# A change to a kernel

A Trainium2 kernel in raw Bass for eight cores. Each change is traced through the code before it is run; then its result is given, and at the end why.

## The inputs

The reference program's inputs, by name, type and shape, before any split over the cores:

~~~text
L0_attn_x: float32 [8, 2048, 2048]
L0_attn_Wi: float32 [128, 2048]
L0_attn_Wo: float32 [2048, 128]
L0_attn_A_log: float32 [128, 16]
L0_attn_Wb: float32 [16, 128]
L0_attn_Wc: float32 [16, 128]
L0_attn_Wdt: float32 [128, 128]
L0_attn_b_dt: float32 [128]
L0_attn_Wg: float32 [128, 2048]
L0_ffn_w_norm: float32 [2048]
L0_ffn_w_gv: float32 [16384, 2048]
L0_ffn_w_out: float32 [2048, 8192]
~~~

## The kernel

This version passes the check below. Parts that the changes do not touch are left out, as marked.

~~~python
import contextlib
import numpy as np
import concourse.bass as bass
import concourse.mybir as mybir
from concourse.bass_utils import run_bass_kernel_spmd
F32 = mybir.dt.float32
BF16 = mybir.dt.bfloat16
FP8 = mybir.dt.float8e4
FP16 = mybir.dt.float16
ALU = mybir.AluOpType
AF = mybir.ActivationFunctionType
AX = mybir.AxisListType
S = 2048
D = 2048
NSC = 128
KST = 16
H = 8192
TS = 512
NTS = S // TS
DC = D // 128
HC = H // 128
NT = S // 128
EPS = 1e-5
QB = 127.0
MAGIC = 12582912.0
RING = 4
NX = 4
NSTEP = NTS * KST
NHALF = 5
NU = 3
NO = 4
NW = 3
NSET = 2 * HC
GATE, VAL = 1, 0
PB, PD, PC, PA = range(4)
CH = (("P1", PA, "A11", "B11", True), ("P7", PD, "S3", "T3", True),
# ... lines 37 to 39 left out
AOP = {"A11": 0, "A12": 1, "A22": 2, "S1": 3, "S2": 4, "S3": 5, "S4": 6}
SUM, SSQ, MU, MU2, VAR, SD, RS, V1, V2, SD2, RI, GM, HM, RH, SR, SUMB = range(16)
def n_sign(jp, h, i):
    p = (0, 2, 1, 3)[i] if jp == 0 else i
    return 4 * (2 * jp + (h == VAL)) + p + 1
def n_wsum(jp, h, name):
    return 4 * (2 * jp + (h == VAL)) + {"S3": 1, "S1": 2, "S2": 3, "S4": 4}[name]
def n_prod(n, name):
    order = ("P1", "P2", "P7", "P6", "P4", "P3", "P5") if n == 0 else tuple(c[0] for c in CH)
    return 7 * n + order.index(name) + 1
def n_snap(n, name):
    return 4 * n + ("p1", "p7", "u2", "u4").index(name) + 1
def n_gate(n, v):
    return 2 * (n // 2) + v + 1
def front_loads():
    seq = [("wi",), ("wg",)] + [("xq", 0, c) for c in range(4)] + [("wo",)]
    g = [0]
    def act(n=1):
        for _ in range(n):
            if g[0] < 2 * HC - 2:
                seq.append(("act", g[0]))
                g[0] += 1
    def dve(keep=False):
        if g[0] < 2 * HC - (0 if keep else 2):
            seq.append(("keep" if keep else "dve", g[0]))
            g[0] += 1
    act(2)
    for t in range(NSTEP + 22):
        q, k = divmod(t, KST)
        if t < NSTEP and q + 1 < NTS and k in (1, 3, 5, 7):
            seq.append(("xq", q + 1, (k - 1) // 2))
        act(2 if t < NSTEP and t % 4 == 3 else 1)
        if t >= NSTEP + 8:
            dve()
    for _ in range(NTS):
        dve()
        act()
    while g[0] < 2 * HC - 2:
        act()
        dve()
    dve(True)
    dve(True)
    return seq
def half_loads():
    seq, o = [], 0
    for n in range(NSET):
        jp, s = divmod(n, 4)
        if n == 0:
            seq += [("gv", 0, VAL, i) for i in (0, 2, 1, 3)]
        for i in range(4):
            if s in (0, 2) or jp == HC // 2 - 1:
                if o < 4 * HC:
                    seq.append(("out", o))
                    o += 1
            elif jp + 1 < HC // 2:
                seq.append(("gv", jp + 1, GATE if s == 1 else VAL, i))
    return seq
G_TILES = [(j, h) for j in range(2, HC) for h in (1, 0)] + [(0, 0), (1, 0), (0, 1), (1, 1)]
def build_program():
    nc = bass.Bass("TRN2", target_bir_lowering=False)
    st = contextlib.ExitStack()
    def din(name, shape):
        return nc.dram_tensor(name, shape, F32, kind="ExternalInput").ap()
    xq = din("xq", [NTS, 4, 128, 4 * TS])
    xn = din("xn", [NT, 128, D])
    wiT = din("wiT", [128, DC * NSC])
    wgT = din("wgT", [128, DC * NSC])
    wdtT = din("wdtT", [NSC, NSC])
    wbT = din("wbT", [NSC, KST])
    wcT = din("wcT", [NSC, KST])
    woT = din("woT", [NSC, D])
    alog = din("alog", [NSC, KST])
    bdt = din("bdt", [NSC, 1])
    wnrep = din("wnrep", [128, D])
    wgvt = din("wgvt", [HC, 2, 128, DC * 128])
    woutT = din("woutT", [HC, 128, D])
    out = nc.dram_tensor("out", [NT, 128, D], F32, kind="ExternalOutput").ap()
    u_sp = nc.dram_tensor("u_sp", [NT, HC // 2, 128, 256], F32, kind="Internal").ap()
    y_sp = nc.dram_tensor("y_sp", [NSC, S], F32, kind="Internal").ap()
    wo_sp = nc.dram_tensor("wo_sp", [NSC, D], BF16, kind="Internal").ap()
    qo_sp = nc.dram_tensor("qo_sp", [HC, 128, D // 2], BF16, kind="Internal").ap()
    def sb(stack, name, shape, dt, side="left"):
        return stack.enter_context(nc.sbuf_tensor(name, shape, dt, side=side))
    def ps(stack, name, shape, dt=F32):
        return stack.enter_context(nc.psum_tensor(name, shape, dt))
    onesf = sb(st, "onesf", [128, 128], F32)
    identf = sb(st, "identf", [128, 128], F32)
    identb = sb(st, "identb", [128, 128], BF16)
    magn = sb(st, "magn", [128, 1], F32)
    magp = sb(st, "magp", [128, 1], F32)
    epsc = sb(st, "epsc", [128, 1], F32)
# ... lines 131 to 198 left out
    py = ps(pA, "py", [NSC, TS])
# ... lines 200 to 205 left out
    def sem(name):
        return st.enter_context(nc.semaphore(name))
# ... lines 208 to 243 left out
    FL = front_loads()
    FM = {what[:2] if what[0] in ("act", "dve", "keep") else what: m
          for m, what in enumerate(FL)}
    R0 = -(len(FL) - 2) % RING
    def rslot(m):
        return (R0 + m) % RING
    def rturn(m):
        return (m - (rslot(m) - R0) % RING) // RING + 1
    HL = half_loads()
    HM_ = {what: m for m, what in enumerate(HL)}
    def hslot(m):
        return (4 + m) % NHALF
    def hturn(m):
        return (m - (hslot(m) - 4) % NHALF) // NHALF + 1
    def hap(m):
        return ring[:, hslot(m) * 1024:(hslot(m) + 1) * 1024]
    def col(kind, i, n=1):
        return st1[:, kind * NT + i:kind * NT + i + n]
    def half(buf, q):
        return buf[:, (q % 2) * TS:(q % 2 + 1) * TS]
    def akb(t):
        return ak[:, (t % 3) * TS:(t % 3 + 1) * TS]
    def rs(i):
        return res[:, (i % NX) * D:(i % NX + 1) * D]
    def qbi(i):
        return qb[:, (i % 2) * D:(i % 2 + 1) * D]
    xbf = q1[:].bitcast(BF16)
    def xb(q, c):
        return xbf[:, (q * DC + 4 * c) * TS:(q * DC + 4 * c + 4) * TS]
    T_OF = (Ta, Tb)
    def bop(p, name):
        B = lambda kh, q: q1[:, ((2 * p + q) * DC + 8 * kh) * TS:
                             ((2 * p + q) * DC + 8 * kh + 8) * TS]
        if name[0] == "T" and name != "T4":
            i = int(name[1]) - 1
            return T_OF[p][:, i * 8 * TS:(i + 1) * 8 * TS]
        return {"B11": B(0, 0), "B12": B(0, 1), "T4": B(0, 1), "B21": B(1, 0),
                "B22": B(1, 1)}[name]
    def n_T(p, name):
        return 4 * p + {"T3": 1, "T1": 2, "T2": 3, "T4": 4}[name]
    def aop(jp, h, name):
        c = ((2 * jp + (h == VAL)) % NW * 7 + AOP[name]) * 1024
        return wop[:, c:c + 1024]
    def wsrc(jp, h, i):
        return wgvt[2 * jp + i // 2, h][:, (i % 2) * 1024:(i % 2 + 1) * 1024]
    def osrc(i):
        return woutT[i // 2][:, (i % 2) * 1024:(i % 2 + 1) * 1024]
    def n_wfree(jp, h):
        if h == GATE:
            return n_prod(4 * (jp - 2) + 3, "P5") if jp >= 2 else 0
        return n_prod(4 * (jp - 1) + 2, "P5") if jp >= 1 else 0
    def bank(h, b):
        c = ((0 if h == GATE else 4) + b) * TS
        return pvg[:, c:c + TS]
    def bank2(h, b):
        c = ((0 if h == GATE else 4) + b) * TS
        return pvg[:, c:c + 2 * TS]
    def snap_of(i):
        return sn[:, i * TS:(i + 1) * TS]
    def two(buf, v):
        return buf[:, 2 * v * TS:(2 * v + 2) * TS]
    def ubm(m):
        return ub[:, (m % NU) * 2 * TS:(m % NU + 1) * 2 * TS]
    def four(ap):
        return ap.rearrange("p (j t w) -> p j t w", j=2, t=4)
    def quarter(n, v):
        return 2 * ((n // 2) % 2) + v
# ... lines 311 to 317 left out
    def wq(j):
        return (qoa if j < HC // 2 else qob)[:, j % (HC // 2) * D:(j % (HC // 2) + 1) * D]
    def stc(m):
        return ring[:, (m % 3) * 1024:(m % 3 + 1) * 1024]
    def acc(i):
        return pvg[:, (i % 2) * D:(i % 2 + 1) * D]
    def lt(i):
        return ta32[:, (i % 2) * D:(i % 2 + 1) * D]
    def bk(ap, b):
        return ap[:, b * TS:(b + 1) * TS]
    def tile_step(t):
        now = divmod(t - 16, 8) if 16 <= t < 16 + NT * 4 else (None, None)
        old = divmod(t - 24, 8) if t >= 24 and (t - 24) % 8 < 6 and (t - 24) // 8 < NT // 2 else (
            None, None)
        return now, old
    LASTS = NSTEP + 22
    def sp_program(e):
# ... lines 335 to 341 left out
        for m, what in enumerate(HL):
            if 1 <= m <= 4:
                e.wait_ge(s_sign, n_sign(0, GATE, hslot(m)))
            elif m > 4:
                half_free(e, HL[m - NHALF])
            half_load(e, m, what)
        for m in range(len(HL) - NHALF, len(HL)):
            half_free(e, HL[m])
        e.wait_ge(s_pr, n_prod(NSET - 3, "P5"))
        for i in range(NO):
            e.wait_ge(ofree[i], 16 * (2 * HC // NO))
        e.dma_start(out=ta32[:, 0:S], in_=y_sp).then_inc(s_y0, 16)
        e.dma_start(out=wo2, in_=wo_sp).then_inc(s_y0, 16)
        for i in range(NU):
            e.wait_ge(ufree[i], 16 * sum(m % NU == i for m in range(NSET - 2)))
        load_u(e, 0)
        load_qo(e, 0)
        load_u(e, 1)
        load_u(e, 2)
        for b in range(1, 4):
            load_qo(e, b)
        e.wait_ge(s_pr, n_prod(NSET - 1, "P5"))
        load_qo(e, 4)
        load_qo(e, 5)
# ... lines 366 to 368 left out
        e.wait_ge(s_tr2, 2)
        e.wait_ge(s_mx, NSET)
        for i in range(NU):
            e.wait_ge(ufree[i], 16 * sum(m % NU == i for m in range(NSET)))
        for c in range(4, 8):
            load_u(e, c)
# ... lines 375 to 388 left out
    def half_free(e, what):
        if what[0] == "gv":
            e.wait_ge(s_sign, n_sign(*what[1:]))
        elif what[1] < 2 * HC:
            e.wait_ge(s_oabs, what[1] + 1)
        else:
            e.wait_ge(s_qo, what[1] - 2 * HC + 1)
    def half_load(e, m, what):
        e.dma_start(out=hap(m), in_=wsrc(*what[1:]) if what[0] == "gv"
                    else osrc(what[1] % (2 * HC))).then_inc(hfull[hslot(m)], 16)
    def load_u(e, m):
        i, c = divmod(m, 8)
        if m >= 3:
            e.wait_ge(s_q2, m - 2)
        e.dma_start(out=stc(m).rearrange("p (j w) -> p j w", j=4),
                    in_=u_sp[i, 4 * c:4 * c + 4].rearrange("j p w -> p j w")).then_inc(
                        ust[m % 3], 16)
    def load_qo(e, b):
        o = (qoa if b < 8 else qob)[:, b % 8 * 4 * D:(b % 8 + 1) * 4 * D]
        e.dma_start(out=o.bitcast(BF16).rearrange("p (j w) -> p j w", j=4),
                    in_=qo_sp[4 * b:4 * b + 4].rearrange("j p w -> p j w")).then_inc(qoin[b], 16)
    def load_ln(e, i):
        if i < 2:
            e.wait_ge(s_yr, 2)
        else:
            e.wait_ge(outd[i % 2], 16 * (i // 2))
        e.dma_start(out=lt(i), in_=xn[i]).then_inc(ltin[i % 2], 16)
    def pe_program(e):
# ... lines 417 to 431 left out
        def dt_mm(q):
            e.wait_ge(s_zb, q + 1)
            e.wait_ge(s_gs, q + 1)
            if q == 0:
                e.wait_ge(s_wdt, 2)
            e.matmul(pg[:], wdt_s[:], half(zbf, q), start=True, stop=True).then_inc(s_dtm, 1)
        def bcast(t, dst, c, done):
            q, k = divmod(t, KST)
            e.matmul(dst[:], wbc_b[:, c + k:c + k + 1].broadcast_to((NSC, 128)), half(zbf, q),
                     start=True, stop=True).then_inc(done, 1)
        def wo_mm(i, h):
            q = i // 4
            if i % 4 == 0 and h == 0:
                e.wait_ge(s_ybf, q + 1)
            if i == 0 and h == 0:
                m = FM[("wo",)]
                e.wait_ge(rfree[rslot(m)], rturn(m))
            if i or h:
                e.wait_ge(s_add, 2 * i + h)
            for c in range(2):
# ... lines 452 to 455 left out
        def trans(i, h):
            if h == 0:
                e.wait_ge(s_qb, i + 1)
            if i or h:
                e.wait_ge(s_q1, 2 * i + h)
            for k in range(8):
                r = e.transpose(ptr[:, k * 128:(k + 1) * 128],
                                qbi(i)[:, (8 * h + k) * 128:(8 * h + k + 1) * 128], identb[:])
            r.then_inc(s_ptr, 1)
# ... lines 465 to 472 left out
        for t in range(LASTS):
            q, k = divmod(t, KST)
            if t < NSTEP:
# ... lines 476 to 479 left out
                if t + 1 < NSTEP:
                    bcast(t + 1, pc, KST, s_pc)
                if k == 0 and q:
                    e.wait_ge(s_yf, q)
                e.matmul(py[:], identf[:], half(pk, t), start=(k == 0),
                         stop=(k == KST - 1)).then_inc(s_yacc, 1)
                if q + 1 < NTS:
                    if k in (2, 4, 6, 8):
                        zg_mm(q + 1, (k - 2) // 2)
                    elif k == 10:
                        dt_mm(q + 1)
            (g, s), (go, so) = tile_step(t)
            if g is not None:
                a, b = 2 * g, 2 * g + 1
                if s == 0:
                    wo_mm(a, 1)
                elif s == 1:
                    wo_mm(b, 0)
                elif s == 2:
                    wo_mm(b, 1)
                elif s == 7 and b + 1 < NT and (b + 1) % 4:
                    wo_mm(b + 1, 0)
            if go is not None:
                a, b = 2 * go, 2 * go + 1
                if 1 <= so < 5:
                    trans(*((a, 0), (a, 1), (b, 0), (b, 1))[so - 1])
            if t < NSTEP and k == KST - 1:
                wo_mm(4 * q, 0)
        for b in range(NTS):
            e.wait_ge(s_dg, b + 1)
            if b >= 2:
                e.wait_ge(s_c1, b - 1)
            e.matmul((pb, pc)[b % 2][:], onesf[:], dg[:, (b % 2) * TS:(b % 2 + 1) * TS],
                     start=True, stop=True).then_inc(s_cm, 1)
        e.wait_ge(s_red, 1)
        e.matmul(pwo[:, 0:1], onesf[:], red2[:, 0:1], start=True, stop=True).then_inc(s_tot, 1)
        e.wait_ge(s_c1, NTS)
        e.wait_ge(s_mean, 1)
        def product(n, x):
            jp, tp, h = n // 4, (n // 2) % 2, 1 - n % 2
            name, b, a, t2, first = CH[x]
            if name == "P1":
                if n >= 2:
                    e.wait_ge(s_yc, n - 1)
                    e.wait_ge(s_sn, n_snap(n - 2, "u4"))
                if n == 2 * HC // 2:
                    e.wait_ge(s_ord, 1)
            elif name == "P6":
                e.wait_ge(s_sn, n_snap(n, "p1"))
            elif name == "P5":
                e.wait_ge(s_sn, n_snap(n, "u2"))
            elif name == "P4":
                e.wait_ge(s_sn, n_snap(n, "p7"))
            elif n >= 2 and name == "P7":
                e.wait_ge(s_x, n - 1)
            if name == "P7" and n == NSET - 1:
                e.wait_ge(s_red2, 1)
            if tp == 0:
                if a[0] == "A":
                    e.wait_ge(s_sign, n_sign(jp, h, {"A11": 0, "A12": 1, "A22": 3}[a]))
                else:
                    e.wait_ge(s_wsum, n_wsum(jp, h, a))
            if t2[0] == "T" and jp == 0:
                e.wait_ge(s_T, n_T(tp, t2))
            w, m, o = aop(jp, h, a), bop(tp, t2), bank(h, b)
            for k in range(8):
                r = e.matmul(o, w[:, k * 128:(k + 1) * 128], m[:, k * TS:(k + 1) * TS],
                             start=(first and k == 0), stop=(k == 7), skip_group_check=not first)
            r.then_inc(s_pr, 1)
        def max_rows(g, h):
            n = NSET - 3 + 2 * g
            e.wait_ge(s_mx, 2 * (n // 2) + 2)
            for i in range(8):
                r = e.transpose(bank2(h, 0)[:, i * 128:(i + 1) * 128],
                                Mx[:, (8 * g + i) * 128:(8 * g + i + 1) * 128], identf[:])
            r.then_inc(s_tr2, 1)
        def rows(g, h):
            for k in (0, 1):
                e.wait_ge(s_dgs, 2 * g + k + 1)
                if k == 0:
                    e.wait_ge(s_x, NSET - 1 + g)
                    e.wait_ge(s_yc, NSET - 1 + g)
                o = bank2(h, 2 - 2 * k)
                for b in range(2):
                    r = e.matmul(o[:, b * TS:(b + 1) * TS], onesf[:],
                                 dg2[:, (2 * k + b) * TS:(2 * k + b + 1) * TS], start=True,
                                 stop=True)
                r.then_inc(s_rows, 1)
        for n in range(NSET):
            for x in ((0, 2, 1, 3, 4) if n == 0 else (0, 1, 2, 3, 4)):
                product(n, x)
            if n == NSET - 2:
                max_rows(0, VAL)
            if n == NSET - 1:
                product(n, 5)
                rows(0, GATE)
            else:
                product(n, 5)
                if n == HC - 1:
                    e.wait_ge(s_ored, 1)
                    e.matmul(bank(GATE, PC)[:, 0:1], onesf[:], red2[:, 1:2], start=True,
                             stop=True).then_inc(s_otot, 1)
            product(n, 6)
        def mm2_begin(i):
            if i < 8:
                if i == 0:
                    e.wait_ge(s_yr, 1)
                    e.wait_ge(s_s2b, 1)
                    e.wait_ge(s_y0, 32)
            if i == 1:
                e.wait_ge(s_yr, 2)
                e.wait_ge(s_s2b, 2)
            if i >= 2:
                e.wait_ge(s_rd, i - 1)
            for b in range(4):
                e.matmul(acc(i)[:, b * TS:(b + 1) * TS], yr[:, i * 128:(i + 1) * 128],
                         wo2[:, b * TS:(b + 1) * TS], start=True, stop=False)
        def mm2(i, c):
            e.wait_ge(s_q2, 8 * i + c + 1)
            for j in range(8 * c, 8 * c + 8):
                if i == 0 and j % 4 == 0:
                    e.wait_ge(qoin[j // 4], 16)
                w = wq(j)
                for b in range(4):
                    r = e.matmul(acc(i)[:, b * TS:(b + 1) * TS],
                                 q2c[(i % 2) * 8 + c][:, j % 8 * 128:(j % 8 + 1) * 128],
                                 w[:, b * TS:(b + 1) * TS], start=False, stop=(j == HC - 1))
            if c == 7:
                r.then_inc(s_mm2, 1)
        mm2_begin(0)
        mm2(0, 0)
        mm2(0, 1)
        max_rows(1, VAL)
        for c in range(4, 8):
            mm2(0, c - 2)
            if c == 5:
                rows(1, VAL)
        mm2(0, 6)
        mm2(0, 7)
# ... lines 619 to 624 left out
        for b in range(4):
            e.matmul(bk(acc(i), b), yr[:, i * 128:(i + 1) * 128], wo2[:, b * TS:(b + 1) * TS],
                     start=True, stop=False)
            for j in range(HC):
                if b == 0 and j % 8 == 0:
                    e.wait_ge(s_q2, 8 * i + j // 8 + 1)
                r = e.matmul(bk(acc(i), b), q2c[(i % 2) * 8 + j // 8][:, j % 8 * 128:(j % 8 + 1) * 128],
                             bk(wq(j), b), start=False, stop=(j == HC - 1))
            r.then_inc(s_lmm, 1)
    def dve_program(e):
        n_chain = [0]
        def done(r):
            n_chain[0] += 1
            r.then_inc(s_dve, 1)
            e.wait_ge(s_dve, n_chain[0])
        def mark(r):
            n_chain[0] += 1
            r.then_inc(s_dve, 1)
            return n_chain[0]
        def cast(what, o):
            m = FM[what]
            e.wait_ge(rfull[rslot(m)], 16 * rturn(m))
            e.tensor_copy(out=o, in_=rap[rslot(m)]).then_inc(rfree[rslot(m)], 1)
        def abs_tile(kind):
# ... lines 649 to 658 left out
            else:
                keep_n.append(mark(r))
        g_order = [(m, w[1]) for m, w in enumerate(FL) if w[0] in ("dve", "keep")]
        g_next, keep_n = [0], []
# ... lines 663 to 676 left out
        def dt_w(q):
            d = half(dt_s, q)
            e.wait_ge(s_ln, q + 1)
            e.tensor_add(out=d, in0=d, in1=sp2[:]).then_inc(s_dt, 1)
            e.wait_ge(s_dt, q + 1)
            e.tensor_mul(out=half(w_s, q), in0=d, in1=pz[:]).then_inc(s_w, 1)
        def mul_u(t):
            q = t // KST
            e.wait_ge(s_pb, t + 1)
            if t % KST == 0:
                e.wait_ge(s_w, q + 1)
            e.tensor_mul(out=half(uk, t), in0=half(w_s, q), in1=pb[:]).then_inc(s_uk, 1)
# ... lines 689 to 708 left out
        def y_out(q):
            e.wait_ge(s_yacc, 16 * q + 16)
            e.wait_ge(s_gs, q + 1)
            if q >= 1:
                e.wait_ge(s_ysp, 16 * (q + 1))
            e.tensor_mul(out=yf[:], in0=py[:], in1=half(gsil, q)).then_inc(s_yf, 1)
            e.wait_ge(s_yf, q + 1)
            if q >= 2:
                e.wait_ge(s_pwo, 2 * (4 * (q - 2) + 3) + 2)
            e.tensor_copy(out=half(ybf, q), in_=yf[:]).then_inc(s_ybf, 1)
        def add_res(i, h):
            r = rs(i)[:, h * 1024:(h + 1) * 1024]
            e.wait_ge(s_pwo, 2 * i + h + 1)
            if h == 0:
                e.wait_ge(xfull[i % NX], 16 * (i // NX + 1))
            e.scalar_tensor_tensor(out=r, in0=pwo[:], scalar=1.0, in1=r, op0=ALU.mult, op1=ALU.add,
                                   accum_out=col(SUMB if h else SUM, i)).then_inc(s_add, 1)
        def mean(i0):
            c = lambda k: col(k, i0, 2)
            e.wait_ge(s_add, 2 * i0 + 4)
            done(e.tensor_add(out=c(SUM), in0=c(SUM), in1=c(SUMB)))
            done(e.tensor_scalar_mul(out=c(MU), in0=c(SUM), scalar1=1.0 / D))
            done(e.tensor_mul(out=c(MU2), in0=c(MU), in1=c(MU)))
        def stats(i0):
            c = lambda k: col(k, i0, 2)
            e.wait_ge(s_sq, i0 + 2)
            e.scalar_tensor_tensor(out=c(VAR), in0=c(SSQ), scalar=1.0 / D, in1=c(MU2),
                                   op0=ALU.mult, op1=ALU.subtract).then_inc(s_var, 1)
        def stats2(i0):
            c = lambda k: col(k, i0, 2)
            e.wait_ge(s_rt, i0 + 1)
            done(e.reciprocal(out=c(RS), in_=c(SD)))
            done(e.tensor_mul(out=c(V1), in0=c(VAR), in1=c(RS)))
            e.tensor_mul(out=c(V2), in0=c(V1), in1=c(RS)).then_inc(s_v2, 1)
        g_marks = {}
        def g_of(i):
            if i == 0:
                e.wait_ge(s_wn, 16)
            e.wait_ge(s_sq, i + 1)
            done(e.scalar_tensor_tensor(out=rs(i), in0=rs(i), scalar=col(MU, i), in1=wnb[:],
                                        op0=ALU.subtract, op1=ALU.mult))
            g_marks[i] = mark(e.tensor_reduce(out=col(GM, i), in_=rs(i), axis=AX.X, op=ALU.max,
                                              apply_absolute_value=True))
        def scales(i0):
            c = lambda k: col(k, i0, 2)
            e.wait_ge(s_dve, g_marks[i0 + 1])
            e.wait_ge(s_rt, i0 + 2)
            done(e.reciprocal(out=c(RI), in_=c(SD2)))
            done(e.tensor_mul(out=c(RI), in0=c(RI), in1=c(RS)))
            done(e.tensor_mul(out=c(HM), in0=c(GM), in1=c(RI)))
            done(e.tensor_scalar_max(out=hcl[:, i0:i0 + 2], in0=c(HM), scalar1=EPS))
            done(e.reciprocal(out=c(RH), in_=hcl[:, i0:i0 + 2]))
            done(e.scalar_tensor_tensor(out=c(SR), in0=c(RH), scalar=QB, in1=c(RI), op0=ALU.mult,
                                        op1=ALU.mult))
        def round_up(i):
            e.tensor_scalar(out=rs(i), in0=rs(i), scalar1=col(SR, i), scalar2=MAGIC, op0=ALU.mult,
                            op1=ALU.add).then_inc(s_rnd, 1)
        def tsum(p, x):
            def sub(name, a, b):
                e.tensor_tensor(out=bop(p, name), in0=bop(p, a), in1=bop(p, b),
                                op=ALU.subtract).then_inc(s_T, 1)
            if x == 0:
                e.wait_ge(s_q1, 2 * (8 * p + 7) + 2)
                sub("T3", "B22", "B12")
            elif x == 1:
                sub("T1", "B12", "B11")
            elif x == 2:
                e.wait_ge(s_T, n_T(p, "T1"))
                sub("T2", "B22", "T1")
                e.wait_ge(s_T, n_T(p, "T2"))
            elif x == 3:
                sub("T4", "B21", "T2")
        dt_w(0)
        mul_u(0)
        for t in range(LASTS):
            q, k = divmod(t, KST)
            if t < NSTEP:
                scan(t)
                if q + 1 < NTS and k == 13:
                    dt_w(q + 1)
            (g, s), (go, so) = tile_step(t)
            if g is not None:
                a, b = 2 * g, 2 * g + 1
                if s == 0:
                    add_res(a, 0)
                elif s == 1:
                    add_res(a, 1)
                elif s == 2:
                    add_res(b, 0)
                elif s == 3:
                    add_res(b, 1)
                    mean(a)
                elif s == 4:
                    g_of(a)
                elif s == 5:
                    stats(a)
                    g_of(b)
                elif s == 6:
                    stats2(a)
                elif s == 7:
                    scales(a)
                    round_up(a)
            if go is not None and so == 0:
                round_up(2 * go + 1)
            if t < NSTEP:
                if k == KST - 1:
                    y_out(q)
            elif t >= NSTEP + 8:
                abs_tile("dve")
            if t == NSTEP + 3:
# ... lines 819 to 821 left out
                e.wait_ge(s_ybf, NTS)
            if t > NSTEP + 3 and t % 2 == 0 and t < NSTEP + 12:
                tsum(0, (t - NSTEP - 4) // 2)
        e.wait_ge(s_qb, NT)
# ... lines 826 to 854 left out
        def wsums(jp, h):
            A = lambda name: aop(jp, h, name)
            def tt(o, a, b, op):
                e.tensor_tensor(out=A(o), in0=a, in1=b, op=op, saturate=False).then_inc(s_wsum, 1)
# ... lines 859 to 867 left out
        def combine(n, v):
            h, m, q = 1 - n % 2, 2 * (n // 2) + v, quarter(n, v)
            p, snv, sgv = bank2(h, 2 * v), two(sn, v), two(sg, v)
            s_done = s_x if v == 0 else s_yc
            e.wait_ge(s_pr, n_prod(n, "P4" if v == 0 else "P5"))
            e.wait_ge(s_sn, n_snap(n, "u2" if v == 0 else "u4"))
            if h == GATE:
                if n >= 1:
                    e.wait_ge(s_mx, n_gate(n - 1, v))
                e.tensor_add(out=sgv, in0=p, in1=snv).then_inc(s_done, 1)
                e.wait_ge(s_done, n + 1)
                cc = c1b[:, q * TS:(q + 1) * TS].rearrange("p (b w) -> p b w", b=1).broadcast_to(
                    (128, 2, TS))
                o3 = sgv.rearrange("p (b w) -> p b w", b=2)
                e.scalar_tensor_tensor(out=o3, in0=o3, scalar=wsc[:, 2:3], in1=cc, op0=ALU.mult,
                                       op1=ALU.mult).then_inc(s_g, 1)
            else:
                o = ubm(m).rearrange("p (t j w) -> p j t w", j=2, t=4)
                if m >= NU:
                    e.wait_ge(ufree[m % NU], 16 * (m // NU))
                e.tensor_add(out=o, in0=four(p), in1=four(snv)).then_inc(s_done, 1)
                e.wait_ge(s_done, n + 1)
                e.wait_ge(s_silu, n_gate(n - 1, v))
                e.tensor_mul(out=o, in0=o, in1=four(sgv)).then_inc(s_u, 1)
        def largest(n, v):
            m, q = 2 * (n // 2) + v, quarter(n, v)
            o = Mx[:, q * TS:(q + 1) * TS].rearrange("p (t w) -> p t w", t=4)
            a = two(sg, v).rearrange("p (t j w) -> p j t w", j=2, t=4)
            e.wait_ge(s_ua, m + 1)
            if m < 2:
                e.wait_ge(s_mx0, 1)
            if n >= 4:
                e.wait_ge(s_mx, m - 3)
            done(e.tensor_max(out=o, in0=a[:, 0], in1=o))
            e.tensor_max(out=o, in0=a[:, 1], in1=o).then_inc(s_mx, 1)
        def mean_out():
            e.wait_ge(s_oabs, 2 * HC)
            e.tensor_reduce(out=red2[:, 1:2], in_=acco[:], axis=AX.X, op=ALU.add).then_inc(
                s_ored, 1)
            e.wait_ge(s_otot, 1)
            e.tensor_scalar(out=wsc[:, 3:4], in0=bank(GATE, PC)[:, 0:1], scalar1=1.0 / (H * D),
                            scalar2=EPS, op0=ALU.mult, op1=ALU.max).then_inc(s_ord, 1)
            e.wait_ge(s_ord, 1)
            done(e.reciprocal(out=wsc[:, 4:5], in_=wsc[:, 3:4]))
            e.tensor_scalar_mul(out=wsc[:, 5:6], in0=wsc[:, 3:4], scalar1=1.0 / QB).then_inc(
                s_so, 1)
        def max_cols(g, h):
            e.wait_ge(s_tr2, g + 1)
            e.tensor_reduce(out=hcl[:, 8 * g:8 * g + 8].rearrange("p (t w) -> p t w", w=1),
                            in_=bank2(h, 0).rearrange("p (t w) -> p t w", t=8), axis=AX.X,
                            op=ALU.max).then_inc(s_red2, 1)
        def out_scales(g):
            s = slice(8 * g, 8 * g + 8)
            c = lambda kind: col(kind, 8 * g, 8)
            e.wait_ge(s_red2, g + 1)
            done(e.tensor_mul(out=c2c[:, s], in0=hcl[:, s], in1=c1c[:, s]))
            done(e.tensor_scalar_max(out=c2c[:, s], in0=c2c[:, s], scalar1=EPS))
            done(e.reciprocal(out=hcl[:, s], in_=c2c[:, s]))
            done(e.scalar_tensor_tensor(out=hcl[:, s], in0=hcl[:, s], scalar=QB, in1=c1c[:, s],
                                        op0=ALU.mult, op1=ALU.mult))
            done(e.tensor_scalar(out=c2c[:, s], in0=c2c[:, s], scalar1=wsc[:, 5:6], scalar2=None,
                                 op0=ALU.mult))
            done(e.tensor_scalar_mul(out=c(V1), in0=c(RS), scalar1=2.0))
            done(e.scalar_tensor_tensor(out=c(V2), in0=c(MU), scalar=-1.0, in1=c(V1),
                                        op0=ALU.mult, op1=ALU.mult))
            done(e.reciprocal(out=c(HM), in_=c2c[:, s]))
            done(e.tensor_mul(out=c(HM), in0=c(HM), in1=c(V1)))
        def diags(g):
            if g:
                e.wait_ge(s_rows, 2)
            else:
                e.wait_ge(s_pr, n_prod(NSET - 3, "P5"))
            for k, ap in enumerate((hcl, col(HM, 0, NT))):
                for i in range(8):
                    r = e.tensor_scalar(out=dg2[:, (8 * k + i) * 128:(8 * k + i + 1) * 128],
                                        in0=identf[:], scalar1=ap[:, 8 * g + i:8 * g + i + 1],
                                        scalar2=None, op0=ALU.mult)
                r.then_inc(s_dgs, 1)
        def y_rows(g, h):
            e.wait_ge(s_rows, 2 * g + 2)
            e.wait_ge(s_y0, 32)
            e.tensor_mul(out=yr[:, 2 * g * TS:2 * (g + 1) * TS],
                         in0=ta32[:, 2 * g * TS:2 * (g + 1) * TS],
                         in1=bank2(h, 0)).then_inc(s_yr, 1)
        def quant(m):
# ... lines 953 to 960 left out
            done(e.tensor_tensor(out=u3, in0=u3, in1=sc, op=ALU.mult))
            if i >= 2 and c == 0:
                e.wait_ge(s_mm2, i - 1)
            if m in (0, 4):
                e.wait_ge(s_pr, n_prod(NSET - (3 if m < 4 else 1), "P5"))
            e.tensor_scalar(out=q2c[(i % 2) * 8 + c], in0=uc, scalar1=MAGIC, scalar2=-MAGIC,
                            op0=ALU.add, op1=ALU.add).then_inc(s_q2, 1)
        for i in (0, 2):
            a = ring[:, i * 1024:(i + 1) * 1024]
            e.tensor_scalar(out=a, in0=a, scalar1=wsc[:, 1:2], scalar2=MAGIC, op0=ALU.mult,
                            op1=ALU.add).then_inc(s_tsd, 1)
        wsums(0, GATE)
        for n in range(NSET):
            jp, s = divmod(n, 4)
            if n >= 1:
                combine(n - 1, 1)
            if s == 0 and n:
                wsums(jp, VAL)
            elif s == 3 and jp + 1 < HC // 2:
                wsums(jp + 1, GATE)
            if n == NSET - 1:
                diags(0)
            if n == 0:
                wsums(0, VAL)
            if n >= 1 and n % 2 == 0:
                largest(n - 1, 0)
            if n == NSET - 2:
                largest(n - 1, 1)
                max_cols(0, VAL)
            if n == NSET - 1:
                y_rows(0, GATE)
                quant(0)
                quant(1)
            combine(n, 0)
            if n == NSET - 2:
                out_scales(0)
            elif n >= 1 and n % 2 == 0:
                largest(n - 1, 1)
            if n == HC - 1:
                mean_out()
        combine(NSET - 1, 1)
        largest(NSET - 1, 0)
        largest(NSET - 1, 1)
        quant(2)
        quant(3)
        max_cols(1, VAL)
        out_scales(1)
        diags(1)
        for c in range(4, 8):
            quant(c)
            if c == 5:
                y_rows(1, VAL)
        def finish(i):
            c = lambda k: col(k, i)
            e.wait_ge(s_mm2, i + 1)
            e.wait_ge(s_lnt, i + 1)
            e.scalar_tensor_tensor(out=lt(i), in0=acc(i), scalar=c2c[:, i:i + 1], in1=lt(i),
                                   op0=ALU.mult, op1=ALU.add,
                                   accum_out=col(SUM, i)).then_inc(s_r2, 1)
            e.wait_ge(s_r2, i + 1)
            done(e.tensor_scalar_mul(out=c(MU), in0=c(SUM), scalar1=1.0 / D))
            done(e.tensor_mul(out=c(MU2), in0=c(MU), in1=c(MU)))
            e.wait_ge(s_rd, i + 1)
            e.scalar_tensor_tensor(out=c(VAR), in0=c(SSQ), scalar=1.0 / D, in1=c(MU2),
                                   op0=ALU.mult, op1=ALU.subtract).then_inc(s_var2, 1)
            e.wait_ge(s_sd2, i + 1)
            done(e.reciprocal(out=c(RS), in_=c(SD)))
            e.tensor_scalar(out=lt(i), in0=lt(i), scalar1=c(MU), scalar2=c(RS), op0=ALU.subtract,
                            op1=ALU.mult).then_inc(s_fin, 1)
        for i in range(NT - 1):
            for c in range(8):
                quant(8 * (i + 1) + c)
            if i < NT - 2:
                finish(i)
# ... lines 1035 to 1065 left out
    def act_program(e):
        n_chain = [0]
        def done(r):
            n_chain[0] += 1
            r.then_inc(s_act, 1)
            e.wait_ge(s_act, n_chain[0])
        g_order = [(m, w[1]) for m, w in enumerate(FL) if w[0] == "act"]
        g_next = [0]
        def abs_tile(n=1):
            for _ in range(n):
                if g_next[0] >= len(g_order):
                    return
                m, i = g_order[g_next[0]]
                g_next[0] += 1
                e.wait_ge(rfull[rslot(m)], 16 * rturn(m))
                e.activation(out=rap[rslot(m)], in_=rap[rslot(m)], func=AF.Abs,
                             accum_out=accg[:, i:i + 1]).then_inc(rfree[rslot(m)], 1)
        def xload(i):
            if i < NT:
                e.dma_start(out=rs(i), in_=xn[i]).then_inc(xfull[i % NX], 16)
        def zg_out(q):
            e.wait_ge(s_zg, q + 1)
            if q >= 2:
                e.wait_ge(s_pc, 16 * (q - 1))
            e.copy(out=half(zbf, q), in_=pz[:]).then_inc(s_zb, 1)
            if q >= 2:
                e.wait_ge(s_yf, q - 1)
            e.activation(out=half(gsil, q), in_=pg[:], func=AF.Silu).then_inc(s_gs, 1)
# ... lines 1094 to 1113 left out
        def square(i):
            e.wait_ge(s_add, 2 * i + 2)
            if i >= 1:
                e.wait_ge(s_sq, i)
            e.activation(out=sqj[:], in_=rs(i), func=AF.Square,
                         accum_out=col(SSQ, i)).then_inc(s_sq, 1)
        def root(i0, k):
            c = lambda kind: col(kind, i0, 2)
            e.wait_ge(s_v2 if k else s_var, i0 // 2 + 1)
            if i0 == 0 and k == 0:
                e.wait_ge(s_vconst, 4)
            e.activation(out=c(SD2 if k else SD), in_=c(V2 if k else VAR), func=AF.Sqrt,
                         bias=epsc[:]).then_inc(s_rt, 1)
        def round_down(i):
            e.wait_ge(s_rnd, i + 1)
            if i >= 2:
                e.wait_ge(s_ptr, 2 * (i - 2) + 2)
            e.activation(out=qbi(i), in_=rs(i), func=AF.Identity, bias=magn[:]).then_inc(s_qb, 1)
        def trans_out(i, h):
            ts, c0 = i // 4, (i % 4) * 128
            o = q1[:, (ts * DC + 8 * h) * TS:(ts * DC + 8 * h + 8) * TS].rearrange(
                "p (k w) -> p k w", k=8)[:, :, c0:c0 + 128]
            e.wait_ge(s_ptr, 2 * i + h + 1)
            e.copy(out=o, in_=ptr.ap().rearrange("p (k w) -> p k w", k=8)).then_inc(s_q1, 1)
# ... lines 1138 to 1142 left out
        for t in range(LASTS):
            q, k = divmod(t, KST)
            if t < NSTEP and q + 1 < NTS:
                if k == 10:
                    zg_out(q + 1)
                elif k == 11:
                    softplus(q + 1)
            abs_tile(2 if t < NSTEP and t % 4 == 3 else 1)
            (g, s), (go, so) = tile_step(t)
            if g is not None:
                if s == 6:
                    root(2 * g, 0)
                elif s == 7:
                    root(2 * g, 1)
                elif s == 2:
                    square(2 * g)
                elif s == 4:
                    square(2 * g + 1)
            if go is not None:
# ... lines 1162 to 1178 left out
        def sign(jp, h, i, a):
            o = aop(jp, h, ("A11", "A12", None, "A22")[i]) if i != 2 else wa21[:]
            if i == 2 and (jp, h) != (0, GATE):
                e.wait_ge(s_wsum, n_wsum(jp, h, "S1") - 4)
            if i == 0 and n_wfree(jp, h):
                e.wait_ge(s_pr, n_wfree(jp, h))
            e.activation(out=o, in_=a, func=AF.Sign, bias=magn[:], saturate=False).then_inc(
                s_sign, 1)
        n_scaled = [2]
        def tern(jp, h, i):
            n_scaled[0] += 1
            e.wait_ge(s_ts, n_scaled[0])
            sign(jp, h, i, hap(HM_[("gv", jp, h, i)]))
        def abs_out(i):
            m = HM_[("out", i)]
            e.wait_ge(hfull[hslot(m)], 16 * hturn(m))
            e.activation(out=hap(m), in_=hap(m), func=AF.Abs,
                         accum_out=acco[:, i:i + 1]).then_inc(s_oabs, 1)
        def store_out(i):
            e.wait_ge(s_qo, i + 1)
            e.dma_start(out=qo_sp[i // 2][:, (i % 2) * 512:(i % 2 + 1) * 512],
                        in_=qo_t[:, (i % NO) * 1024:(i % NO + 1) * 1024].bitcast(
                            BF16)).then_inc(ofree[i % NO], 16)
        def tern_out(i):
            m = HM_[("out", 2 * HC + i)]
            e.wait_ge(hfull[hslot(m)], 16 * hturn(m))
            if i == 0:
                e.wait_ge(s_so, 1)
            r = e.activation(out=hap(m), in_=hap(m), func=AF.Identity, scale=wsc[:, 4:5],
                             bias=magp[:])
            n_chain[0] += 1
            r.then_inc(s_act, 1)
            if i >= 1:
                store_out(i - 1)
            e.wait_ge(s_act, n_chain[0])
            if i >= NO:
                e.wait_ge(ofree[i % NO], 16 * (i // NO))
            e.activation(out=qo_t[:, (i % NO) * 1024:(i % NO + 1) * 1024], in_=hap(m),
                         func=AF.Sign, bias=magn[:], saturate=False).then_inc(s_qo, 1)
        SN = {"p1": (0, "P1", PA), "u2": (1, "P6", PA), "u4": (2, "P5", PA), "p7": (3, "P7", PD)}
        def snap(n, name):
            i, prod, b = SN[name]
            e.wait_ge(s_pr, n_prod(n, prod))
            if n >= 1:
                e.wait_ge(s_x if i < 2 else s_yc, n)
            e.copy(out=snap_of(i), in_=bank(1 - n % 2, b)).then_inc(s_sn, 1)
        def through(n, v):
            h, m, q = 1 - n % 2, 2 * (n // 2) + v, quarter(n, v)
            if h == GATE:
                e.wait_ge(s_g, n_gate(n, v))
                e.activation(out=two(sg, v), in_=two(sg, v), func=AF.Silu).then_inc(s_silu, 1)
            else:
                e.wait_ge(s_u, m + 1)
                e.dma_start(out=u_sp[4 * q:4 * q + 4, n // 4].rearrange("t p w -> p t w"),
                            in_=ubm(m).rearrange("p (t w) -> p t w", t=4)).then_inc(
                                ufree[m % NU], 16)
                e.activation(out=two(sg, v), in_=ubm(m), func=AF.Abs).then_inc(s_ua, 1)
        n_o = [0]
        def job(n, i):
            jp, s = divmod(n, 4)
            if s in (0, 2) or jp == HC // 2 - 1:
                o = n_o[0]
                if o < 2 * HC:
                    abs_out(o)
                elif o < 4 * HC:
                    tern_out(o - 2 * HC)
                else:
                    return
                n_o[0] += 1
            elif jp + 1 < HC // 2:
                tern(jp + 1, GATE if s == 1 else VAL, i)
        for x, i in enumerate((0, 2, 1, 3)):
            if i % 2 == 0:
                e.wait_ge(s_tsd, i // 2 + 1)
            else:
                e.wait_ge(s_ts, i // 2 + 1)
            sign(0, GATE, i, ring[:, i * 1024:(i + 1) * 1024])
        for n in range(NSET):
            snap(n, "p1")
            if n >= 1:
                through(n - 1, 0)
            if n == 0:
                tern(0, VAL, 0)
                tern(0, VAL, 2)
            else:
                snap(n, "p7")
                job(n, 0)
                through(n - 1, 1)
            if n == 0:
                snap(n, "p7")
                tern(0, VAL, 1)
            snap(n, "u2")
            if n == 0:
                tern(0, VAL, 3)
                job(n, 0)
            job(n, 1)
            job(n, 2)
            job(n, 3)
            if n == NSET - 2:
                store_out(2 * HC - 1)
            if n == NSET - 1:
                rows_out(e, 0, GATE)
            snap(n, "u4")
        through(NSET - 1, 0)
        through(NSET - 1, 1)
        def scale_ln(i):
            e.wait_ge(ltin[i % 2], 16 * (i // 2 + 1))
            e.activation(out=lt(i), in_=lt(i), func=AF.Identity, scale=col(V1, i),
                         bias=col(V2, i)).then_inc(s_lnt, 1)
        rows_out(e, 1, VAL)
        def finish(i):
            e.wait_ge(s_r2, i + 1)
            e.activation(out=acc(i), in_=lt(i), func=AF.Square,
                         accum_out=col(SSQ, i)).then_inc(s_rd, 1)
            e.wait_ge(s_var2, i + 1)
            e.activation(out=col(SD, i), in_=col(VAR, i), func=AF.Sqrt,
                         bias=epsc[:]).then_inc(s_sd2, 1)
        for i in range(NT - 1):
            scale_ln(i)
            if i < NT - 2:
                finish(i)
        i, c = NT - 1, lambda k: accg[:, k:k + 1]
        scale_ln(i)
        for b in range(4):
            if b == 0:
                finish(i - 1)
            e.wait_ge(s_lr2, b + 1)
            e.activation(out=bk(acc(i), b), in_=bk(lt(i), b), func=AF.Square,
                         accum_out=c(4 + b)).then_inc(s_lsq, 1)
        e.wait_ge(s_lvar, 1)
        e.wait_ge(s_lsq, 4)
        e.activation(out=c(12), in_=c(7), func=AF.Sqrt, scale=1.0 / D, bias=c(11)).then_inc(
            s_lsd, 1)
# ... lines 1312 to 1317 left out
    def rows_out(e, g, h):
        e.wait_ge(s_rows, 2 * g + 1)
        if g == 0:
            e.wait_ge(s_silu, NSET)
        e.copy(out=s2b[:, 2 * g * TS:2 * (g + 1) * TS], in_=bank2(h, 2)).then_inc(s_s2b, 1)
    def pool_program(e):
# ... lines 1324 to 1336 left out
        def decay(t):
            q, k = divmod(t, KST)
            if t == 0:
                e.wait_ge(s_nega, 1)
            if k == 0:
                e.wait_ge(s_dt, q + 1)
            if t >= 3:
                e.wait_ge(s_st, t - 2)
            e.tensor_scalar(out=akb(t), in0=half(dt_s, q), scalar1=nega[:, k:k + 1], scalar2=1.0,
                            op0=ALU.mult, op1=ALU.add).then_inc(s_ak, 1)
        decay(0)
        decay(1)
        for t in range(LASTS):
            q, k = divmod(t, KST)
            if t < NSTEP and q + 1 < NTS and k in (1, 3, 5, 7):
                c = (k - 1) // 2
                m = FM[("xq", q + 1, c)]
                e.wait_ge(rfull[rslot(m)], 16 * rturn(m))
                e.tensor_copy(out=xb(q + 1, c), in_=rap[rslot(m)]).then_inc(rfree[rslot(m)], 1)
            if t + 2 < NSTEP:
                decay(t + 2)
            if k == 1 and 0 < q <= NTS:
                e.wait_ge(s_yf, q)
                e.dma_start(out=y_sp[:, (q - 1) * TS:q * TS], in_=yf[:]).then_inc(s_ysp, 16)
        e.wait_ge(s_mean, 1)
        def scale(a):
            e.tensor_scalar(out=a, in0=a, scalar1=wsc[:, 1:2], scalar2=MAGIC, op0=ALU.mult,
                            op1=ALU.add).then_inc(s_ts, 1)
        def scale_half(jp, h, i):
            m = HM_[("gv", jp, h, i)]
            e.wait_ge(hfull[hslot(m)], 16 * hturn(m))
            scale(hap(m))
        for i in (1, 3):
            scale(ring[:, i * 1024:(i + 1) * 1024])
        for i in (0, 2, 1, 3):
            scale_half(0, VAL, i)
        e.memset(Mx[:], 0.0).then_inc(s_mx0, 1)
        for jp in range(1, HC // 2):
            for h in (GATE, VAL):
                for i in range(4):
                    scale_half(jp, h, i)
# ... lines 1378 to 1388 left out
def kernel(L0_attn_x, L0_attn_Wi, L0_attn_Wo, L0_attn_A_log, L0_attn_Wb,
# ... lines 1390 to 1394 left out
    B = x.shape[0]
# ... lines 1396 to 1407 left out
    for b in range(B):
# ... lines 1409 to 1411 left out
        m["xn"] = f(x[b]).reshape(NT, 128, D)
        in_maps.append(m)
    res = run_bass_kernel_spmd(nc, in_maps, core_ids=list(range(B)))
    out = np.empty((B, S, D), np.float32)
# ... lines 1416 to 1419 left out
~~~

## The check

Each version is built for the chip and then run in the instruction-level simulator with its race detector on. The run must end, and the outputs must be finite and agree with the reference within bounds. A version can fail by a data race, a semaphore race, a deadlock, NaN or inf, wrong values, a read of memory that it has not written, or a refusal by the build. The simulator fills memory that was never written with NaN and refuses most reads of bytes that still belong to an earlier tile.

## Change 1, to the kernel above

~~~diff
--- before.py
+++ after.py
@@ -80,19 +80,26 @@
     dve(True)
     dve(True)
     return seq
+ABS_SETS = 44
+def out_jobs(n):
+    if n >= NSET - 4:
+        return (3, 3, 2, 0)[n - NSET + 4]
+    if n % 2:
+        return 0
+    if n == ABS_SETS - 2:
+        return 2 * HC - 6 * (ABS_SETS // 2 - 1)
+    return 6 if n < ABS_SETS else 3
 def half_loads():
     seq, o = [], 0
     for n in range(NSET):
         jp, s = divmod(n, 4)
         if n == 0:
             seq += [("gv", 0, VAL, i) for i in (0, 2, 1, 3)]
-        for i in range(4):
-            if s in (0, 2) or jp == HC // 2 - 1:
-                if o < 4 * HC:
-                    seq.append(("out", o))
-                    o += 1
-            elif jp + 1 < HC // 2:
-                seq.append(("gv", jp + 1, GATE if s == 1 else VAL, i))
+        for i in range(out_jobs(n)):
+            seq.append(("out", o))
+            o += 1
+        if s in (1, 3) and jp + 1 < HC // 2:
+            seq += [("gv", jp + 1, GATE if s == 1 else VAL, i) for i in range(4)]
     return seq
 G_TILES = [(j, h) for j in range(2, HC) for h in (1, 0)] + [(0, 0), (1, 0), (0, 1), (1, 1)]
 def build_program():
@@ -522,7 +529,7 @@
                 if n >= 2:
                     e.wait_ge(s_yc, n - 1)
                     e.wait_ge(s_sn, n_snap(n - 2, "u4"))
-                if n == 2 * HC // 2:
+                if n == ABS_SETS:
                     e.wait_ge(s_ord, 1)
             elif name == "P6":
                 e.wait_ge(s_sn, n_snap(n, "p1"))
@@ -575,7 +582,7 @@
                 rows(0, GATE)
             else:
                 product(n, 5)
-                if n == HC - 1:
+                if n == ABS_SETS - 1:
                     e.wait_ge(s_ored, 1)
                     e.matmul(bank(GATE, PC)[:, 0:1], onesf[:], red2[:, 1:2], start=True,
                              stop=True).then_inc(s_otot, 1)
@@ -996,7 +1003,7 @@
                 out_scales(0)
             elif n >= 1 and n % 2 == 0:
                 largest(n - 1, 1)
-            if n == HC - 1:
+            if n == ABS_SETS - 1:
                 mean_out()
         combine(NSET - 1, 1)
         largest(NSET - 1, 0)
@@ -1234,19 +1241,20 @@
                                 ufree[m % NU], 16)
                 e.activation(out=two(sg, v), in_=ubm(m), func=AF.Abs).then_inc(s_ua, 1)
         n_o = [0]
-        def job(n, i):
+        def jobs(n, part):
             jp, s = divmod(n, 4)
-            if s in (0, 2) or jp == HC // 2 - 1:
+            k = out_jobs(n)
+            first = (k + 2) // 3
+            for i in range(first) if part == 0 else range(first, k):
                 o = n_o[0]
                 if o < 2 * HC:
                     abs_out(o)
-                elif o < 4 * HC:
+                else:
                     tern_out(o - 2 * HC)
-                else:
-                    return
                 n_o[0] += 1
-            elif jp + 1 < HC // 2:
-                tern(jp + 1, GATE if s == 1 else VAL, i)
+            if s in (1, 3) and jp + 1 < HC // 2:
+                for i in (0,) if part == 0 else (1, 2, 3):
+                    tern(jp + 1, GATE if s == 1 else VAL, i)
         for x, i in enumerate((0, 2, 1, 3)):
             if i % 2 == 0:
                 e.wait_ge(s_tsd, i // 2 + 1)
@@ -1262,7 +1270,7 @@
                 tern(0, VAL, 2)
             else:
                 snap(n, "p7")
-                job(n, 0)
+                jobs(n, 0)
                 through(n - 1, 1)
             if n == 0:
                 snap(n, "p7")
@@ -1270,10 +1278,8 @@
             snap(n, "u2")
             if n == 0:
                 tern(0, VAL, 3)
-                job(n, 0)
-            job(n, 1)
-            job(n, 2)
-            job(n, 3)
+                jobs(n, 0)
+            jobs(n, 1)
             if n == NSET - 2:
                 store_out(2 * HC - 1)
             if n == NSET - 1:
~~~

### Trace

1. Hunks in order.
 - (a) New `ABS_SETS = 44` and `out_jobs(n)`. `half_loads` is rebuilt on it, which alters the order of the tiles in the five `ring` halves (`hslot`, `hturn`, `hfull`).
 - (b) PE: the `s_ord` wait of P1 moves from n = 64 to n = 44.
 - (c) PE: the matmul into `bank(GATE, PC)` with `s_ored`/`s_otot` moves from n = 63 to n = 43.
 - (d) DVE: `mean_out()` moves from n = 63 to n = 43.
 - (e) ACT: `job(n, i)` becomes `jobs(n, part)`, with the count of `out` tiles per set taken from `out_jobs`.
 - (f) ACT call sites: one `jobs(n, 0)` before `through(n - 1, 1)` (at n = 0 after `tern(0, VAL, 3)`), and one `jobs(n, 1)` after it.

2. Totals. HC = 64 and NSET = 128, so 128 abs passes and 128 tern passes are owed.
 - Even n from 0 to 40: 21 sets of 6, which is 126. n = 42: `2 * HC - 6 * (ABS_SETS // 2 - 1)` = 128 - 126 = 2. The abs sum is exactly 128, ending in set 42.
 - Even n from 44 to 122: 40 sets of 3, which is 120. The last four sets give 3, 3, 2, 0, which is 8. The tern sum is 128.
 - The removed `else: return` guarded o >= 256. Now o ends at 256 after set 126, so `tern_out` is never given an index above 127.

3. Does ACT consume `ring` tiles in the order SP loads them? In `HL`, the `out` tiles of a set come first, then its gv tiles. Below n = 124, outs occur only for even n and gv only for odd n; from 124 on, `jp + 1 < HC // 2` is 32 < 32, so there is no gv. No set mixes the two except n = 0. There `HL` has gv 0, 2, 1, 3 and then outs 0 to 5; ACT runs `tern` 0, 2, 1, 3, then `jobs(0, 0)` and `jobs(0, 1)`. The orders agree.

4. The split into parts: `first = (k + 2) // 3` gives 2 for 6, 1 for 3, 1 for 2 and 0 for 0. Part 1 runs `range(first, k)`, so each index is taken once. For tern, part 0 takes i = 0 and part 1 takes 1, 2, 3, so `s_sign` counts still match `n_sign`, and the Pool loop over `range(4)` still matches `s_ts`.

5. Slots. Six outs in a row exceed five halves: can that stall? At n = 0, m = 4 is out 0 in slot 3, after `s_sign` for GATE. m = 5..8 need `HL[0..3]`, the four VAL signs. m = 9 (out 5) needs `HL[4]`, out 0, hence `s_oabs >= 1`. ACT does out 0 without needing out 5, so loading moves on. A middle trip behaves likewise: the gv tiles after outs need only earlier `s_oabs` or `s_qo` values, and Pool waits only on `hfull`. ACT waits on Pool only at its own gv tile, whose predecessors it has already finished. Each slot has one load in flight, because the free wait for `HL[m - NHALF]` precedes it, so `16 * hturn(m)` is met by one load alone. `half_free` reads the kind and index from `HL` itself, so it follows the new order.

6. `mean_out` at n = 43. It needs `s_oabs` = 128. ACT delivers that in set 42, whose waits reach DVE only up to `combine(41, 1)` and `combine(41, 0)`, earlier than DVE's n = 43 tail. DVE reaches the call after `combine(43, 0)`, needing P4 and u2 of 43; PE issues P4 before its `s_ored` wait. PE then stops after product 5 until the reduce, and P5 follows. ACT's u4 snap of 43 waits for P5 and nothing in the reduce waits for that snap. There is no cycle.

7. The bank. `h = 1 - n % 2` makes set 43 VAL, so `bank(GATE, PC)` belongs to set 42. PC is 2, and `bank2(h, 2)` of GATE is read by `combine(42, 1)`, the first thing DVE does at n = 43; it waits on `s_done` for its add before the reduce that raises `s_ored`. Snaps of set 42 read PA and PD, other banks. PE's write is therefore after the last reader. DVE reads it back after `s_otot`. Set 44, GATE, would overwrite PC, but P1 of n = 44 first waits `s_ord`, raised by that read. An odd ABS_SETS would have broken this; 44 is even, as 64 was.

8. `tern_out(0)` runs at n = 44 and waits `s_so`, raised at the end of `mean_out`. Column `wsc[:, 4:5]` is completed by `done(...)` before the `s_so` instruction, so the scale is written. `wsc[:, 5:6]` is read much later in `out_scales`.

9. The end. Tern indices 120–122 run at 124, 123–125 at 125, 126 and 127 at 126. Each `tern_out(i)` stores i - 1, so only store 127 is left. `store_out(2 * HC - 1)` stands after `jobs(126, 1)` and waits `s_qo >= 128`, met by the instruction just before. `qo_t` slot reuse still waits `ofree[i % NO]`.

10. Tern work now reaches into set 126: does anything reuse its memory too early? SP frees the last five halves by `s_qo`, then waits each `ofree` for 16 * 32 = 512, before `load_u` overwrites `ring` through `stc` and before `load_qo` reads `qo_sp`. DVE's `quant(0)` sits at n = 127 and consumes those loads. `diags(0)` follows `combine(126, 1)`, which waits u4 of 126, snapped after the tern work. Where `dg2` and `qoa` lie is left out; their printed waits are unchanged.

11. Deadlock at the end? ACT in 126 needs `combine(125, 0)`, `combine(125, 1)` and SP loads, none behind `quant`. At 126 `largest(125, 1)` needs `s_ua` from `through(125, 1)`, which follows `jobs(126, 0)`; that job needs only SP, which waits on earlier `s_qo`. SP then reaches `load_u(e, 0)` while PE and DVE go on to 127, so `quant(0)` is fed. Closed.

12. Left out: parts of `sp_program`, `pool_program`, `quant` and `wsums`. No printed line names the removed `job`. Values do not change: the same tiles, the same `acco` columns, the same scale.

13. Weighing: the riskiest new access is the matmul into `bank(GATE, PC)` at n = 43. `e.wait_ge(s_ored, 1)` behind `combine(42, 1)` closes its front and the `s_ord` wait at n = 44 closes its back. The later finish of the tern stream is closed by the `ofree` waits. The forecast is that the version passes.

Verdict before the run: it passes the check (chance of passing: 91 in 100).

### Result

The version passed the check. It also gave the right result on a Trainium2 chip.

## Why change 1 passed

A near version deadlocked:

~~~text
DeadlockException: Deadlock detected!
simulate(): machine quiescent with 5 timeline(s) still parked — deadlock:
  Core 0: ACT waits for an instruction of its own.
  Core 0: ACT is stuck at I-23046 (EventSemaphore, just before kernel.py:1206): qo (Sem168) is 126 and must be >= 128. ACT I-23065 (Activation, kernel.py:1223) would add 1, but comes 19 instructions after this wait, on the same engine; 1 more instruction would add to it.
[cut]
~~~

From that version to this one:

~~~diff
--- before.py
+++ after.py
@@ -84,5 +84,5 @@
 def out_jobs(n):
     if n >= NSET - 4:
-        return 2
+        return (3, 3, 2, 0)[n - NSET + 4]
     if n % 2:
         return 0
~~~

HC is 64 and NSET is 128, so 128 tern tiles are owed. Even sets 44 to 122 return 3 each, 40 sets and 120 tiles; the last four owe 8. The place most easily broken is the last store. After `jobs(126, 1)`, ACT runs `store_out(2 * HC - 1)`, whose `e.wait_ge(s_qo, i + 1)` asks for 128. ACT itself raises `s_qo`, once per `tern_out`. So all 128 must be issued by the end of set 126, and `return (3, 3, 2, 0)[n - NSET + 4]` does that: 120 + 3 + 3 + 2 = 128.

The near version's `return 2` also sums to 8, but spreads 2, 2, 2, 2, so set 126 ends at 126. The message fits: qo "is 126 and must be >= 128", and I-23065, which would add 1, comes 19 instructions later on ACT, with one more to follow. Those are the two tiles of set 127, behind the wait. The rule, from code and message: an engine that runs its stream in order cannot pass a wait that only its own later instructions meet.

The earlier mean also holds: `combine(42, 1)` ends the last read of `bank(GATE, PC)` before `s_ored`, and `s_ord` holds P1 of set 44.

The trace in hindsight. The forecast was right, for the right cause. Step 9 decided it: tern indices 126 and 127 run at 126, so `s_qo >= 128` is met by the instruction before the store. Recounted, steps 2 to 10 hold but for one sentence of step 5, among them the 128 totals, 16 * 32 = 512 and the parts 2, 1, 1, 0.

Step 5 is false in "the gv tiles after outs need only earlier `s_oabs` or `s_qo` values". That is so after six outs; from set 42 on only two or three outs stand between gv groups, so five places back can be another gv tile. The first two gv tiles of set 47, for example, wait in `half_free` for `s_sign` of the last two of set 45. ACT runs those signs earlier in its stream, so the step's conclusion stands.

Step 11 is false in "that job needs only SP": `tern_out(126)` also waits `ofree[2]` for 16 * 31 = 496, met by 31 stores, 2 to 122, all already issued by ACT, so its conclusion stands.

The pass settles, for the simulator, the doubts about ring order and the tail. Step 10's placement of `dg2` and `qoa` rested on left-out lines; the right result on a chip was also reported.

To carry over. When work is redistributed over loop iterations, check the running count at each fixed point that waits for the total, not only the final sum. Here a store after set 126 needs every increment from its own engine to be issued by then.
